# Skipping tensor-engine work for unused routed blocks: hidden transpose and placeholder semaphore increments

A Trainium2 kernel in raw Bass, reviewed for correctness before it was run.

## The reference

~~~python
import numpy as np
import jax
import jax.numpy as jnp
def _softmax(x, axis=-1):
    return jax.nn.softmax(x, axis=axis)
def _gelu(x):
    return jax.nn.gelu(x, approximate=True)
def _silu(x):
    return jax.nn.silu(x)
def _sigmoid(x):
    return jax.nn.sigmoid(x)
def _layernorm(x, axis=-1, eps=1e-05):
    m = jnp.mean(x, axis=axis, keepdims=True)
    v = jnp.var(x, axis=axis, keepdims=True)
    return (x - m) / jnp.sqrt(v + eps)
def _scatter_add(tgt, idx, src, axis=0):
    return tgt.at[idx].add(src)
def _segment_sum(src, seg, n):
    return jax.ops.segment_sum(src, seg, n)
kernel_name = 'mk_xattn_ffn_d1_seqx_r4_c8221f'
def setup_inputs(seed: int=0):
    np.random.seed(seed)
    _w = jnp.asarray
    def _rec_inputs():
        import jax
        import jax.numpy as jnp
        _rk = jax.random.key(seed)
        x = -0.000125 + 0.9999 * jax.random.normal(jax.random.fold_in(_rk, 1), (8, 256, 512), jnp.float32)
        _lenS = 256 - jax.random.randint(jax.random.fold_in(_rk, 7), (8,), 0, max(1, 256 // 4) + 1, jnp.int32)
        _lenS2 = 256 - jax.random.randint(jax.random.fold_in(_rk, 8), (8,), 0, max(1, 256 // 4) + 1, jnp.int32)
        _ctx_2048P = jax.random.normal(jax.random.fold_in(_rk, 11), (8, 16, 512), jnp.float32)
        _ctx_2048c = jax.random.dirichlet(jax.random.fold_in(_rk, 511), 0.3 * jnp.ones((16,), jnp.float32), (8, 256))
        _ctx_2048t = jnp.einsum('bsk,bkd->bsd', _ctx_2048c, _ctx_2048P)
        _ctx_2048t = _ctx_2048t * jax.lax.rsqrt(jnp.mean(jnp.square(_ctx_2048t)) + 1e-12) * 0.953939
        ctx_2048 = 0.00139358 + 0.999369 * (_ctx_2048t + 0.3 * jax.random.normal(jax.random.fold_in(_rk, 611), (8, 256, 512), jnp.float32))
        return (x, ctx_2048)
    x, ctx_2048 = _rec_inputs()
    def _L0_xattn_setup():
        import jax, jax.numpy as jnp
        import numpy as np
        key = jax.random.key(seed)
        k = jax.random.split(key, 6)
        B, S, D, NKV = (4, 1024, 512, 64)
        inv = D ** (-0.5)
        return {'x': jax.random.normal(k[0], (B, S, D), jnp.float32), 'W_qkv': jax.random.normal(k[1], (3 * D, D), jnp.float32) * inv, 'W_o': jax.random.normal(k[2], (D, D), jnp.float32) * inv, 'beta_q': jnp.array(1.0, jnp.float32), 'beta_k': jnp.array(1.0, jnp.float32), 'gate': jnp.array(0.0, jnp.float32), 'log_tau': jnp.array(0.0, jnp.float32), 'K_mem': jax.random.normal(k[3], (B, NKV, D), jnp.float32), 'V_mem': jax.random.normal(k[4], (B, NKV, D), jnp.float32), 'clip_k': 54}
    _L0_xattn_all = _L0_xattn_setup()
    _L0_xattn_in = {k: v for k, v in _L0_xattn_all.items() if k in ('W_qkv', 'W_o', 'beta_q', 'beta_k', 'gate', 'log_tau')}
    del _L0_xattn_all
    def _L0_ffn_setup():
        import jax, jax.numpy as jnp
        import numpy as np
        from jax import lax
        H = 512
        I = 352
        E = 16
        TOP_K = 6
        IS = 2 * I
        def _swiglu(x, w13_, w2_):
            gu = x @ w13_.T
            g, u = jnp.split(gu, 2, axis=-1)
            return jax.nn.silu(g) * u @ w2_.T
        key = jax.random.key(seed)
        ks = jax.random.split(key, 6)
        return {'hidden_states': jax.random.normal(ks[0], (1, 512, H), jnp.float32), 'gate_w': jax.random.normal(ks[1], (E, H), jnp.float32) * 0.02, 'w13': jax.random.normal(ks[2], (E, 2 * I, H), jnp.float32) * 0.02, 'w2': jax.random.normal(ks[3], (E, H, I), jnp.float32) * 0.02, 'sw13': jax.random.normal(ks[4], (2 * IS, H), jnp.float32) * 0.02, 'sw2': jax.random.normal(ks[5], (H, IS), jnp.float32) * 0.02}
    _L0_ffn_all = _L0_ffn_setup()
    _L0_ffn_in = {k: v for k, v in _L0_ffn_all.items() if k in ('gate_w', 'w13', 'w2', 'sw13', 'sw2')}
    del _L0_ffn_all
    return {'x': x, 'ctx_2048': ctx_2048, 'L0_xattn_W_qkv': _L0_xattn_in['W_qkv'], 'L0_xattn_W_o': _L0_xattn_in['W_o'], 'L0_xattn_beta_q': _L0_xattn_in['beta_q'], 'L0_xattn_beta_k': _L0_xattn_in['beta_k'], 'L0_xattn_gate': _L0_xattn_in['gate'], 'L0_xattn_log_tau': _L0_xattn_in['log_tau'], 'L0_ffn_gate_w': _L0_ffn_in['gate_w'], 'L0_ffn_w13': _L0_ffn_in['w13'], 'L0_ffn_w2': _L0_ffn_in['w2'], 'L0_ffn_sw13': _L0_ffn_in['sw13'], 'L0_ffn_sw2': _L0_ffn_in['sw2']}
def reference(x, ctx_2048, L0_xattn_W_qkv, L0_xattn_W_o, L0_xattn_beta_q, L0_xattn_beta_k, L0_xattn_gate, L0_xattn_log_tau, L0_ffn_gate_w, L0_ffn_w13, L0_ffn_w2, L0_ffn_sw13, L0_ffn_sw2):
    import jax
    import jax.numpy as jnp
    def _L0_xattn_ref(x, W_qkv, W_o, beta_q, beta_k, gate, log_tau, K_mem, V_mem, clip_k):
        import jax, jax.numpy as jnp
        import numpy as np
        D = x.shape[-1]
        scale = D ** (-0.5)
        qkv = x @ W_qkv.T
        Q = qkv[..., :D]
        alpha = jax.nn.sigmoid(gate)
        tau = jnp.exp(log_tau)
        coef = (alpha * beta_q + (1.0 - alpha) * beta_k) * scale * tau
        scores = coef * jnp.einsum('bsd,bnd->bsn', Q, K_mem)
        scores = scores - jnp.max(scores, axis=-1, keepdims=True)
        thr = jax.lax.top_k(scores, clip_k)[0][..., -1:]
        scores = jnp.where(scores < thr, -jnp.inf, scores)
        att = jax.nn.softmax(scores, axis=-1)
        out = jnp.einsum('bsn,bnd->bsd', att, V_mem)
        return out @ W_o.T
    def _L0_ffn_ref(hidden_states, gate_w, w13, w2, sw13, sw2):
        import jax, jax.numpy as jnp
        import numpy as np
        from jax import lax
        H = 512
        I = 352
        E = 16
        TOP_K = 6
        IS = 2 * I
        def _swiglu(x, w13_, w2_):
            gu = x @ w13_.T
            g, u = jnp.split(gu, 2, axis=-1)
            return jax.nn.silu(g) * u @ w2_.T
        B, S, Hd = hidden_states.shape
        x = hidden_states.reshape(-1, Hd)
        T = x.shape[0]
        scores = jax.nn.softmax(x @ gate_w.T, axis=-1)
        topk_w, topk_ids = lax.top_k(scores, TOP_K)
        topk_w = topk_w / (topk_w.sum(-1, keepdims=True) + 1e-20)
        combine = jnp.einsum('tk,tke->te', topk_w, jax.nn.one_hot(topk_ids, E, dtype=topk_w.dtype))
        def body(acc, ew):
            w13_e, w2_e, c_e = ew
            y = _swiglu(x, w13_e, w2_e)
            return (acc + c_e[:, None] * y, None)
        out, _ = lax.scan(body, jnp.zeros_like(x), (w13, w2, combine.T))
        out = out + _swiglu(x, sw13, sw2)
        return out.reshape(B, S, Hd)
    x = x + _L0_xattn_ref(_layernorm(x, axis=-1), L0_xattn_W_qkv, L0_xattn_W_o, L0_xattn_beta_q, L0_xattn_beta_k, L0_xattn_gate, L0_xattn_log_tau, ctx_2048, ctx_2048, 54)
    x = x + _L0_ffn_ref(_layernorm(x, axis=-1), L0_ffn_gate_w, L0_ffn_w13, L0_ffn_w2, L0_ffn_sw13, L0_ffn_sw2)
    return x
_drawn_inputs = setup_inputs
def setup_inputs(seed=0):
    import zlib
    import numpy as np
    out = dict(_drawn_inputs(seed))
    spreads = {}
    factors = {'L0_ffn_gate_w': 4.829, 'L0_ffn_w13': 3.842, 'L0_ffn_w2': 3.849}
    for name, (base, spread) in spreads.items():
        noise = np.random.default_rng([zlib.crc32(name.encode()), seed]).standard_normal(out[name].shape)
        drawn = base * np.exp(spread * noise) if base else spread * noise
        out[name] = jnp.asarray(drawn.astype(out[name].dtype))
    for name, factor in factors.items():
        out[name] = (out[name] * factor).astype(out[name].dtype)
    return out
~~~

## The kernel before

This version passed the check below.

Parts that the change does not touch are left out, as marked.

~~~python
from contextlib import ExitStack
import concourse.bass as bass
from concourse import mybir
F32 = mybir.dt.float32
F32R = mybir.dt.float32r
BF16 = mybir.dt.bfloat16
I32 = mybir.dt.int32
ALU = mybir.AluOpType
ACT = mybir.ActivationFunctionType
AX = mybir.AxisListType
P = 128
BATCH, SEQ, D = 8, 256, 512
KEEP = 54
TOKENS = BATCH * SEQ
TILES = TOKENS // P
TPB = SEQ // P
KC = D // P
NC = SEQ // P
EXPERTS, TOPK = 16, 6
INNER = 352
HC = 3
HPAD = HC * P
ROUTED = TOKENS * TOPK // P + EXPERTS
BLOCKS = TILES + ROUTED + TILES
SETS = EXPERTS + 2
W13 = KC * 2 * INNER
WSET = W13 + HC * D
SLOT = 2 * WSET
HALF_A = WSET - 2 * INNER - HC * D
SLOTS = 3
STEADY = 2
UNROLL = 4
READY = 3
RING = 12
EPS = 1e-5
SCALE = float(D) ** -0.5
ROUNDS = -(-KEEP // 8)
DVE_STEPS, ROUTER_STEPS = 36, 13
LOWEST = -3.0e38
SENTINEL, TAKEN = -1.0, -2.0
class Steps:
# ... lines 42 to 52 left out
    def enter(self, i, first, per):
        self.before, self.per, self.base, self.n = self.n, per, i * per + (self.n - first * per), 0
    def leave(self, count):
        assert self.n == self.per, f"{self.sem}: {self.n} steps in an iteration, not {self.per}"
        self.base, self.n = 0, self.before + count * self.per
def xattn_moe(nc, x, ctx_n, ctx_t, wq_t, wo_t, beta_q, beta_k, gate, log_tau, gate_w_t,
              w13, w2, sw13, sw2, out):
    with ExitStack() as stack:
        def sb(name, shape, dt=F32):
            return stack.enter_context(nc.sbuf_tensor(name, shape, dt))
        def sem(name):
            return stack.enter_context(nc.semaphore(name))
        xn2_dram = nc.dram_tensor("xn2_dram", [TOKENS, D], F32, kind="Internal")
        sorted_dram = nc.dram_tensor("sorted_dram", [ROUTED * P, D], F32, kind="Internal")
        y_dram = nc.dram_tensor("y_dram", [ROUTED * P, D], F32, kind="Internal")
# ... lines 68 to 193 left out
        ps = stack.enter_context(nc.psum_tensor("ps", [P, 8, 512], F32))
# ... lines 195 to 273 left out
        bx_hi = sem("bx_hi")
        bx_lo = sem("bx_lo")
        gu_mm = sem("gu_mm")
        silu_ready = sem("silu_ready")
        hid_ready = sem("hid_ready")
        ht_mm = sem("ht_mm")
        ht_hi = sem("ht_hi")
        ht_lo = sem("ht_lo")
        down_mm = sem("down_mm")
        y_taken = sem("y_taken")
        y_stored = [sem(f"y_stored{j}") for j in range(2)]
# ... lines 285 to 317 left out
        def _(sp):
# ... lines 319 to 338 left out
            def iteration(i):
# ... lines 340 to 345 left out
                    sp.wait_ge(cn_split, i * 2 + 2)
                    load_ctx_n(i + 1)
                if 0 <= i + 1 < ROUTED // 16 if isinstance(i, int) else True:
                    for half in range(2):
                        sp.dma_start(sorted_v[:, bass.ds(i * 16 + (half * 8 + 16), 8), :],
                                     zeros.unsqueeze(1).broadcast_to([P, 8, D])).then_inc(zero_filled, 16)
            def load_down(at, dn, e, done):
                for c in range(HC):
                    rows = P if c < HC - 1 else rest
                    sp.dma_start(at[0:rows, c * D:(c + 1) * D], dn[c * P:c * P + rows, e, :]).then_inc(done, 16)
            sp.wait_ge(zeros_made, 1)
            for i in range(-2, STEADY):
                iteration(i)
            sp.wait_ge(wqo_split, 2)
            sp.dma_start(stage[:, 0:HALF_A], sw13_v[:, 0, 0:HALF_A]).then_inc(set0_in[0], 16)
            with sp.Fori(STEADY, BATCH - 3) as i:
                iteration(i)
            iteration(BATCH - 3)
            iteration(BATCH - 2)
            sp.wait_ge(first_lo, 1)
            sp.wait_ge(pads_zeroed, 1)
            sp.dma_start(stage[:, 0:W13 - HALF_A], sw13_v[:, 0, HALF_A:W13]).then_inc(set0_in[1], 16)
            load_down(stage[:, W13 - HALF_A:WSET - HALF_A], sw2_v, 0, set0_in[1])
            iteration(BATCH - 1)
            def load_block(n, src, tile, j, free=True):
                if free:
                    sp.wait_ge(bx_mm, n - UNROLL + 1)
                sp.dma_start(xb[j], src[:, tile, :]).then_inc(xb_in[j], 16)
            sp.wait_ge(xt_mm, BATCH)
            sp.wait_ge(xn2_stored, 16 * (BATCH - 2))
            load_block(0, xn2_v, 0, 0, free=False)
            load_block(1, xn2_v, 1, 1, free=False)
            iteration(BATCH)
            sp.wait_ge(pads_zeroed, 2)
            sp.dma_start(raw[:, 0:W13], w13_v[:, 0, :]).then_inc(set1_in, 16)
            load_down(raw[:, W13:WSET], w2_v, 0, set1_in)
            iteration(BATCH + 1)
            sp.wait_ge(xn2_stored, 16 * BATCH)
            sp.wait_ge(x2_mm, BATCH)
            load_block(2, xn2_v, 2, 2, free=False)
            load_block(3, xn2_v, 3, 3, free=False)
            with sp.Fori(1, TILES // UNROLL) as g:
                for j in range(UNROLL):
                    n = g * UNROLL + j
                    sp.wait_ge(scattered[j], g * (16 * TOPK))
                    sp.nop(nofuse=True)
                    load_block(n, xn2_v, n, j)
            for j in range(UNROLL):
                sp.wait_ge(scattered[j], 16 * TOPK * TILES // UNROLL)
            with sp.Fori(4, 4 + 1) as g:
                for j in range(UNROLL):
                    load_block(g * UNROLL + j, sorted_v, g * UNROLL + (j - TILES), j)
            with sp.Fori(5, 4 + ROUTED // UNROLL) as g:
                for j in range(UNROLL):
                    n = g * UNROLL + j
                    load_block(n, sorted_v, n - TILES, j)
                    m = n - UNROLL
                    sp.wait_ge(y_taken, m + 1)
                    sp.dma_start(y_v[:, m - TILES, :], ys[j % 2]).then_inc(y_stored[j % 2], 16)
            for j in range(UNROLL):
                n, m = TILES + ROUTED + j, TILES + ROUTED - UNROLL + j
                load_block(n, xn2_v, j, j)
                sp.wait_ge(y_taken, m + 1)
                sp.dma_start(y_v[:, m - TILES, :], ys[j % 2]).then_inc(y_stored[j % 2], 16)
            with sp.Fori(1, TILES // UNROLL) as g:
                for j in range(UNROLL):
                    t = g * UNROLL + j
                    load_block(t + (TILES + ROUTED), xn2_v, t, j)
                    sp.wait_ge(row_added, (t + (1 - UNROLL)) * TOPK)
                    sp.dma_start(out_v[:, t - UNROLL, :], acc[:, t - UNROLL, :]).then_inc(out_stored, 16)
            for t in range(TILES - UNROLL, TILES):
                sp.wait_ge(row_added, (t + 1) * TOPK)
                sp.dma_start(out_v[:, t, :], acc[:, t, :]).then_inc(out_stored, 16)
            sp.wait_ge(out_stored, 16 * TILES)
        @block.tensor
        def _(pe):
            def scores(b):
                pe.wait_ge(q_lo, b + 1)
                pe.wait_ge(ct_split, b * 2 + 2)
                if within(b - 1):
                    pe.wait_ge(sc_taken, b)
                for t in range(TPB):
                    prods = [(q[:, c, t * P:(t + 1) * P], k[:, c, :])
                             for c in range(KC) for q, k in parts3(qt, ct)]
                    for n, (q, k) in enumerate(prods):
                        mm = pe.matmul(ps_sc[:, t, :], q, k, start=n == 0, stop=n == len(prods) - 1)
                mm.then_inc(sc_mm, 1)
            def transpose_x(b):
                pe.wait_ge(xn_ready, b * 2 + 2)
                if within(b - 1):
                    pe.wait_ge(xt_lo, b)
                for t in range(TPB):
                    for c in range(KC):
                        mm = pe.transpose(ps_xt[:, c, t * P:(t + 1) * P], xn[:, t, c * P:(c + 1) * P], ident[:, :])
                mm.then_inc(xt_mm, 1)
            def queries(b):
                if isinstance(b, int) and b == 0:
                    pe.wait_ge(wqo_split, 1)
                pe.wait_ge(xt_lo, b + 1)
                for j in range(KC):
                    prods = [(w[:, c, j * P:(j + 1) * P], a[:, c, :])
                             for c in range(KC) for w, a in parts3(wq, xt)]
                    for n, (w, a) in enumerate(prods):
                        mm = pe.matmul(ps_qo[:, j, :], w, a, start=n == 0, stop=n == len(prods) - 1)
                mm.then_inc(q_mm, 1)
            def transpose_probs(b):
                pe.wait_ge(probs_ready, b * 2 + 2)
                if within(b - 2):
                    pe.wait_ge(rexp_ready, b - 1)
                for t in range(TPB):
                    for c in range(NC):
                        mm = pe.transpose(ps_pt[:, c, t * P:(t + 1) * P], probs[:, t, c * P:(c + 1) * P], ident[:, :])
                mm.then_inc(pt_mm, 1)
            def attend(b):
                pe.wait_ge(pt_lo, b + 1)
                pe.wait_ge(cn_split, b * 2 + 2)
                for j in range(KC):
                    prods = [(v[:, c, j * P:(j + 1) * P], a[:, c, :])
                             for c in range(NC) for v, a in parts3(cn, pt)]
                    for n, (v, a) in enumerate(prods):
                        mm = pe.matmul(ps_qo[:, j, :], v, a, start=n == 0, stop=n == len(prods) - 1)
                mm.then_inc(o_mm, 1)
            def project(b):
                if isinstance(b, int) and b == 0:
                    pe.wait_ge(wqo_split, 2)
                pe.wait_ge(o_lo, b + 1)
                for t in range(TPB):
                    prods = [(o[:, c, t * P:(t + 1) * P], w[:, c, :])
                             for c in range(KC) for o, w in parts3(ot, wo)]
                    for n, (o, w) in enumerate(prods):
                        mm = pe.matmul(ps_y[t], o, w, start=n == 0, stop=n == len(prods) - 1)
                    mm.then_inc(y_mm, 1)
            def transpose_x2(b):
                pe.wait_ge(xn2_ready, b * 2 + 2)
                pe.wait_ge(x1_ready, b * 2 + 2)
                for t in range(TPB):
                    for c in range(KC):
                        mm = pe.transpose(ps_x2[:, c, t * P:(t + 1) * P], xn2[:, t, c * P:(c + 1) * P], ident[:, :])
                mm.then_inc(x2_mm, 1)
            def logits(b):
                pe.wait_ge(x2_taken, b + 1)
                for t in range(TPB):
                    for c in range(KC):
                        mm = pe.matmul(ps_lg[:, t, :], x2[:, c, t * P:(t + 1) * P], raw_gw[:, c, :],
                                       start=c == 0, stop=c == KC - 1)
                mm.then_inc(lg_mm, 1)
            def block_transpose(n, j):
                pe.wait_ge(xb_in[j], ((n - j) // UNROLL + 1) * 16 if isinstance(n, int)
                           else n * (16 // UNROLL) + (16 - j * (16 // UNROLL)))
                if not (isinstance(n, int) and n == 0):
                    pe.wait_ge(bx_lo, n)
                for c in range(KC):
                    mm = pe.transpose(ps_bx[:, c, :], xb[j][:, c * P:(c + 1) * P], ident[:, :])
                mm.then_inc(bx_mm, 1)
            def gate_up(n, j, off):
                pe.wait_ge(bx_lo, n + 1)
                for c in range(KC):
                    for part, (a, weights) in enumerate(((bx[j % 2][0], (0, WSET)), (bx[j % 2][1], (0,)))):
                        for half, bank in ((0, ps_g), (1, ps_u)):
                            for w in weights:
                                at = w + c * 2 * INNER + half * INNER
                                mm = pe.matmul(bank, a[:, c, :], slots[:, bass.ds(off + at, INNER)],
                                               start=c == 0 and part == 0 and w == 0,
                                               stop=c == KC - 1 and part == 1)
                mm.then_inc(gu_mm, 1)
            def hidden_transpose(n):
                pe.wait_ge(hid_ready, n + 1)
                if not (isinstance(n, int) and n == 0):
                    pe.wait_ge(ht_lo, n)
                for c in range(HC):
                    mm = pe.transpose(ps_ht[:, c, :], hid[:, c * P:(c + 1) * P], ident[:, :])
                mm.then_inc(ht_mm, 1)
            def down(n, j, off):
                pe.wait_ge(ht_lo, n + 1)
                if not (isinstance(n, int) and n < 2):
                    pe.wait_ge(y_taken, n - 1)
                for c in range(HC):
                    for part, (a, weights) in enumerate(((hth, (0, WSET)), (htl, (0,)))):
                        for w in weights:
                            at = w + W13 + c * D
                            mm = pe.matmul(ps_y[j % 2], a[:, c, :], slots[:, bass.ds(off + at, D)],
                                           start=c == 0 and part == 0 and w == 0,
                                           stop=c == HC - 1 and part == 1)
                mm.then_inc(down_mm, 1)
            def ranks():
                pe.wait_ge(sel_ready, BATCH)
                flat = sel[:, :, :].rearrange("p t e -> p (t e)")
                flat_rank = ps_rank.rearrange("p t e -> p (t e)")
                pe.matmul(flat_rank, upper[:, :], flat, start=True, stop=False)
                for t in range(TILES - 1):
                    rest = TILES - 1 - t
                    pe.matmul(ps_rank[:, t + 1:TILES, :], ones[:, :], sel[:, t:t + 1, :].broadcast_to([P, rest, EXPERTS]),
                              start=False, stop=False)
                mm = pe.matmul(flat_rank, upper[:, 0:1].broadcast_to([P, P]), flat, start=False, stop=True)
                mm.then_inc(rank_mm, 1)
                for t in range(TILES):
                    mm = pe.matmul(ps_tot, ones[:, :], sel[:, t, :], start=t == 0, stop=t == TILES - 1)
                mm.then_inc(rank_mm, 1)
            def slot_of(n):
                return pe.value_load(slot_tab[0:1, bass.ds(n, 1)], min_val=0, max_val=(SLOTS - 1) * SLOT)
            def if_used(used, n, product, ready, count, done):
                if used is None:
                    product()
                    return
                with pe.If(used > n):
                    product()
                with pe.Else():
                    pe.wait_ge(ready, count)
                    pe.nop(nofuse=True).then_inc(done, 1)
            def group(g, start=0, static=None, used=None):
                before = static if static is not None else slot_of(g * UNROLL - 1)
                for j in range(start, UNROLL):
                    n = g * UNROLL + j
                    here = static
                    if static is None:
                        here = slot_of(n)
                        sets = pe.value_load(ready_tab[0:1, bass.ds(n, 1)], min_val=READY, max_val=SETS - 1 + READY)
                    block_transpose(n + 1, (j + 1) % UNROLL)
                    hidden_transpose(n - 1)
                    if static is None:
                        pe.wait_ge(w_ready, sets)
                    if_used(used, n, lambda: gate_up(n, j, here), bx_lo, n + 1, gu_mm)
                    if_used(used, n - 1, lambda: down(n - 1, j - 1, before), ht_lo, n, down_mm)
                    before = here
            def iteration(i):
                if within(i - 1):
                    transpose_probs(i - 1)
                if within(i - 2):
                    transpose_x2(i - 2)
                if within(i + 2):
                    transpose_x(i + 2)
                if within(i + 1):
                    scores(i + 1)
                if within(i - 1):
                    attend(i - 1)
                if within(i - 2):
                    logits(i - 2)
                if isinstance(i, int) and i == BATCH:
                    block_transpose(0, 0)
                if within(i - 1):
                    project(i - 1)
                if within(i + 2):
                    queries(i + 2)
            pe.wait_ge(consts_made, 5)
            for i in range(-2, STEADY):
                iteration(i)
            with pe.Fori(STEADY, BATCH - 3) as i:
                iteration(i)
            for i in range(BATCH - 3, BATCH + 1):
                iteration(i)
            pe.wait_ge(first_lo, 2)
            gate_up(0, 0, 0)
            block_transpose(1, 1)
            transpose_x2(BATCH - 1)
            hidden_transpose(0)
            logits(BATCH - 1)
            block_transpose(2, 2)
            ranks()
            gate_up(1, 1, 0)
            down(0, 0, 0)
            group(0, start=2, static=0)
            with pe.Fori(1, TILES // UNROLL) as g:
                group(g, static=0)
            pe.wait_ge(tables_ready, 1)
            with pe.Fori(TILES // UNROLL, (TILES + ROUTED - EXPERTS) // UNROLL) as g:
                group(g)
            used = pe.value_load(used_end[0:1, 0:1], min_val=TILES + ROUTED - EXPERTS, max_val=TILES + ROUTED)
            with pe.Fori((TILES + ROUTED - EXPERTS) // UNROLL, (TILES + ROUTED) // UNROLL) as g:
                group(g, used=used)
            with pe.Fori((TILES + ROUTED) // UNROLL, BLOCKS // UNROLL - 1) as g:
                group(g)
            g = BLOCKS // UNROLL - 1
            last_slot = (SETS - 1) % SLOTS * SLOT
            for j in range(UNROLL):
                n = g * UNROLL + j
                if j + 1 < UNROLL:
                    block_transpose(n + 1, j + 1)
                hidden_transpose(n - 1)
                gate_up(n, j, last_slot)
                down(n - 1, j - 1, last_slot)
            hidden_transpose(BLOCKS - 1)
            down(BLOCKS - 1, UNROLL - 1, last_slot)
        @block.scalar
        def _(act):
            step = Steps(act, act_step)
            def hi(dst, src, done):
                act.activation(dst, src, ACT.Copy).then_inc(done, 1)
            def take_scores(b):
                act.wait_ge(sc_mm, b + 1)
                if within(b - 1):
                    act.wait_ge(sc_free, b * 2)
                act.activation(sc, ps_sc, ACT.Copy, scale=coef).then_inc(sc_taken, 1)
            def exponent(b, t):
                act.wait_ge(max_ready, b * 2 + (t + 1))
                if t == 0 and within(b - 1):
                    act.wait_ge(pt_mm, b)
                step.did(act.activation(shifted[:, t, :], sc[:, t, :], ACT.Identity, bias=negmax[:, t:t + 1]))
                step.order()
                act.activation(probs[:, t, :], shifted[:, t, :], ACT.Exp).then_inc(exp_ready, 1)
            def norm_apply(b, dst, rstd, shift, ready, done):
                act.wait_ge(ready, b + 1)
                for t in range(TPB):
                    act.activation(dst[:, t, :], acc[:, b * 2 + t, :], ACT.Identity, scale=rstd[:, t:t + 1],
                                   bias=shift[:, t:t + 1]).then_inc(done, 1)
            def ln1_apply(b):
                if within(b - 1):
                    act.wait_ge(xt_mm, b)
                norm_apply(b, xn, rstd1, shift1, ln1_rstd, xn_ready)
            def ln2_apply(b):
                if within(b - 1):
                    act.wait_ge(x2_mm, b)
                    act.wait_ge(xn2_stored, b * 16)
                norm_apply(b, xn2, rstd2, shift2, ln2_rstd, xn2_ready)
            def take_x2(b):
                act.wait_ge(x2_mm, b + 1)
                if within(b - 1):
                    act.wait_ge(lg_mm, b)
                hi(x2[:, :, :], ps_x2, x2_taken)
            def router_exp(b):
                act.wait_ge(rmax_ready, b + 1)
                for t in range(TPB):
                    last = act.activation(rexp[:, t, :], ps_lg[:, t, :], ACT.Exp, bias=rneg[:, t:t + 1])
                last.then_inc(rexp_ready, 1)
            def tokens_hi(n, j):
                act.wait_ge(bx_mm, n + 1)
                if not (isinstance(n, int) and n < 2):
                    act.wait_ge(gu_mm, n - 1)
                hi(bx[j % 2][0], ps_bx, bx_hi)
            def hidden_hi(n):
                act.wait_ge(ht_mm, n + 1)
                if not (isinstance(n, int) and n == 0):
                    act.wait_ge(down_mm, n)
                hi(hth, ps_ht, ht_hi)
            def gate_silu(n):
                act.wait_ge(gu_mm, n + 1)
                if not (isinstance(n, int) and n == 0):
                    act.wait_ge(hid_ready, n)
                act.activation(silu, ps_g, ACT.Silu).then_inc(silu_ready, 1)
            def next_hi_piece(piece):
                if piece == 0:
                    act.wait_ge(set1_in, 16 + HC * 16)
                src, high, _ = split_piece(1, piece)
                hi(high, src, next_hi)
            def iteration(i):
                if within(i - 2):
                    ln2_apply(i - 2)
                if within(i - 1):
                    act.wait_ge(pt_mm, i)
                    if within(i - 2):
                        act.wait_ge(o_mm, i - 1)
                    hi(pt[0], ps_pt, pt_hi)
                if within(i - 2):
                    take_x2(i - 2)
                if within(i + 2):
                    act.wait_ge(xt_mm, i + 3)
                    if within(i + 1):
                        act.wait_ge(q_mm, i + 2)
                    hi(xt[0], ps_xt, xt_hi)
                if isinstance(i, int) and i == -2:
                    hi_of_wo_and_coef()
                if within(i):
                    exponent(i, 0)
                    exponent(i, 1)
                if within(i + 1):
                    take_scores(i + 1)
                if within(i - 1):
                    act.wait_ge(o_mm, i)
                    if within(i - 2):
                        act.wait_ge(y_mm, i * 2 - 2)
                    hi(ot[0], ps_qo, o_hi)
                if isinstance(i, int) and i == BATCH:
                    tokens_hi(0, 0)
                if within(i - 2):
                    router_exp(i - 2)
                if within(i + 3):
                    ln1_apply(i + 3)
                if within(i + 2):
                    act.wait_ge(q_mm, i + 3)
                    if within(i + 1):
                        act.wait_ge(sc_mm, i + 2)
                    hi(qt[0], ps_qo, q_hi)
            def hi_of_wo_and_coef():
                act.wait_ge(small_in, 16 * 5)
                act.activation(cf[:, 0:1], scal[:, 2:3], ACT.Exp, scale=-1.0)
                act.activation(cf[:, 1:2], scal[:, 3:4], ACT.Exp).then_inc(coef_exp, 1)
                act.wait_ge(wo_in, 16)
                hi(wo[0], raw_o, wqo_hi)
                act.wait_ge(coef_ready, 1)
            act.wait_ge(wq_in, 16)
            hi(wq[0], raw_q, wqo_hi)
            ln1_apply(0)
            for i in range(-2, STEADY):
                iteration(i)
            with act.Fori(STEADY, BATCH - 3) as i:
                step.enter(i, STEADY, TPB)
                iteration(i)
                step.leave(BATCH - 3 - STEADY)
            def first_hi_half(half):
                act.wait_ge(set0_in[half], 16 + half * HC * 16)
                src, high, _ = split_piece(0, half)
                hi(high, src, first_hi)
            first_hi_half(0)
            iteration(BATCH - 3)
            iteration(BATCH - 2)
            iteration(BATCH - 1)
            first_hi_half(1)
            iteration(BATCH)
            def group(g, start=0, last=False):
                for j in range(start, UNROLL):
                    n = g * UNROLL + j
                    if not (last and j == UNROLL - 1):
                        tokens_hi(n + 1, j + 1)
                    hidden_hi(n - 1)
                    gate_silu(n)
                    if start:
                        next_hi_piece(j)
            gate_silu(0)
            ln2_apply(BATCH - 1)
            act.wait_ge(y_mm, TILES)
            tokens_hi(1, 1)
            take_x2(BATCH - 1)
            hidden_hi(0)
            router_exp(BATCH - 1)
# ... lines 769 to 778 left out
        def _(dve):
            step = Steps(dve, dve_step)
            rstep = Steps(dve, router_step)
            def lo(dst, src, high, ready, count, done):
                dve.wait_ge(ready, count)
                dve.tensor_tensor(dst, src, f32(high), ALU.subtract).then_inc(done, 1)
            def norm_stats(b, stats, mv, ve, negm, out_sem):
                step.order()
# ... lines 787 to 880 left out
            def router_weights(b, part):
                here = sel[:, bass.ds(b * 2, 2), :]
                rstep.order()
                if part == 0:
                    rstep.did(dve.tensor_scalar(rsum[:, :], rwsum[:, :], 1e-20, None, ALU.add))
                    rstep.did(dve.tensor_scalar(here, rq[:, :, 0:EXPERTS], TAKEN, None, ALU.is_equal))
                elif part == 1:
                    rstep.did(dve.reciprocal(rwrec[:, :], rsum[:, :]))
                    rstep.did(dve.tensor_tensor(rexp[:, :, :], rp[:, :, 0:EXPERTS], here, ALU.mult))
                else:
                    dve.tensor_tensor(comb[:, bass.ds(b * 2, 2), :], rexp[:, :, :],
# ... lines 892 to 977 left out
            def tokens_lo(n, j):
                lo(bx[j % 2][1], ps_bx, bx[j % 2][0], bx_hi, n + 1, bx_lo)
            def hidden_lo(n):
                lo(htl, ps_ht, hth, ht_hi, n + 1, ht_lo)
            def hidden(n):
                dve.wait_ge(silu_ready, n + 1)
                if not (isinstance(n, int) and n == 0):
                    dve.wait_ge(ht_mm, n)
                dve.tensor_tensor(hid[:, 0:INNER], silu, ps_u, ALU.mult).then_inc(hid_ready, 1)
            def add_tile(n, j, t):
                dve.wait_ge(down_mm, n + 1)
                dve.tensor_tensor(acc[:, t, :], ps_y[j % 2], acc[:, t, :], ALU.add).then_inc(y_taken, 1)
            def take_y(n, j, stores):
                dve.wait_ge(down_mm, n + 1)
                if stores is not None:
                    dve.wait_ge(y_stored[j % 2], stores)
# ... lines 994 to 1153 left out
            with dve.Fori(first + 1, (TILES + ROUTED) // UNROLL) as g:
                for j in range(UNROLL):
                    n = g * UNROLL + j
                    front(n, j)
                    m = (j - 1) % UNROLL
                    done = (g - first) * 2 + (m // 2 if j else m // 2 - 2)
                    take_y(n - 1, m, done * 16)
            n = TILES + ROUTED
            front(n, 0)
# ... lines 1163 to 1178 left out
        def _(pool):
# ... lines 1180 to 1188 left out
            def split_ctx_n(b):
# ... lines 1190 to 1195 left out
                pool.tensor_tensor(cn[1], raw_cn, f32(cn[0]), ALU.subtract).then_inc(cn_split, 1)
            def root(b, var, ve, negm, rstd, shift, done):
                pool.wait_ge(var, b + 1)
                step.did(pool.tensor_tensor(rstd[:, :], ve[:, :], neghalf[:, :], ALU.pow))
                step.order()
                pool.tensor_tensor(shift[:, :], negm[:, :], rstd[:, :], ALU.mult).then_inc(done, 1)
            def root1(b):
                if within(b - 1):
# ... lines 1204 to 1288 left out
            load_weights(w13_v, w2_v, 2)
            pool.wait_ge(down_mm, TILES)
            split_into(3, 0)
            load_weights(w13_v, w2_v, 3)
            pool.wait_ge(tables_ready, 1)
            with pool.Fori(0, 4) as m:
                step.enter(m, 0, SLOTS)
                for s in range(SLOTS):
                    n = m * SLOTS + (4 + s)
                    done = pool.value_load(end_tab[0:1, bass.ds(m * SLOTS + s, 1)], min_val=TILES + 1, max_val=TILES + ROUTED)
                    pool.wait_ge(down_mm, done)
                    split_into(n, (4 + s) % SLOTS * SLOT)
                    load_weights(w13_v, w2_v, n)
                step.leave(4)
            for n in (16, 17):
                done = pool.value_load(end_tab[0:1, n - 4:n - 3], min_val=TILES + 1, max_val=TILES + ROUTED)
                pool.wait_ge(down_mm, done)
                split_into(n, n % SLOTS * SLOT)
                if n == 16:
# ... lines 1308 to 1329 left out
def kernel(**inputs):
# ... lines 1331 to 1359 left out
    args = [nc.dram_tensor(k, v.shape, _mybir.dt.from_np(v.dtype), kind="ExternalInput").ap()
            for k, v in arrays.items()]
    args.append(nc.dram_tensor("out", (TOKENS, D), _mybir.dt.float32, kind="ExternalOutput").ap())
# ... lines 1363 to 1366 left out
~~~

## The change

The routed part reserves 112 block places, but the expert counts fill fewer, so the last 16 places may hold blocks without tokens. The change extends the existing skip of the gate/up and down products to the hidden transpose, so an unused block costs the tensor engine only its token transpose. In the skipped branch a bare nop raises the semaphore that the product would have raised. The other engines keep their unconditional schedule, and in a skipped branch the tensor engine no longer waits for inputs it does not use.

~~~diff
--- before.py
+++ after.py
@@ -542,16 +542,15 @@
                     mm = pe.matmul(ps_tot, ones[:, :], sel[:, t, :], start=t == 0, stop=t == TILES - 1)
                 mm.then_inc(rank_mm, 1)
             def slot_of(n):
                 return pe.value_load(slot_tab[0:1, bass.ds(n, 1)], min_val=0, max_val=(SLOTS - 1) * SLOT)
-            def if_used(used, n, product, ready, count, done):
+            def if_used(used, n, product, done):
                 if used is None:
                     product()
                     return
                 with pe.If(used > n):
                     product()
                 with pe.Else():
-                    pe.wait_ge(ready, count)
                     pe.nop(nofuse=True).then_inc(done, 1)
             def group(g, start=0, static=None, used=None):
                 before = static if static is not None else slot_of(g * UNROLL - 1)
                 for j in range(start, UNROLL):
@@ -560,13 +559,13 @@
                     if static is None:
                         here = slot_of(n)
                         sets = pe.value_load(ready_tab[0:1, bass.ds(n, 1)], min_val=READY, max_val=SETS - 1 + READY)
                     block_transpose(n + 1, (j + 1) % UNROLL)
-                    hidden_transpose(n - 1)
+                    if_used(used, n - 1, lambda: hidden_transpose(n - 1), ht_mm)
                     if static is None:
                         pe.wait_ge(w_ready, sets)
-                    if_used(used, n, lambda: gate_up(n, j, here), bx_lo, n + 1, gu_mm)
-                    if_used(used, n - 1, lambda: down(n - 1, j - 1, before), ht_lo, n, down_mm)
+                    if_used(used, n, lambda: gate_up(n, j, here), gu_mm)
+                    if_used(used, n - 1, lambda: down(n - 1, j - 1, before), down_mm)
                     before = here
             def iteration(i):
                 if within(i - 1):
                     transpose_probs(i - 1)
~~~

## The check

The check is the build for the chip, then a run in the instruction-level simulator with its race detector on. The run must end, and the outputs must be finite and agree with the reference within bounds. The ways it can end:

A. it passes
B. a data race: two accesses to the same memory (SBUF, PSUM or DRAM) that nothing orders, a PSUM bank conflict among them
C. a semaphore race: a wait that different increments can meet, or an increment or clear that is not ordered with a wait and can change what the wait sees
D. deadlock or hang: instructions wait on each other for ever, whether the build finds the cycle, the simulator stops, or the run times out
E. NaN or inf turns up in an output or on the way
F. wrong values: finite, but they differ from the reference by more than the check allows
G. a read of memory that was never written or still holds another tile's data, or an access out of bounds
H. the build refuses the kernel: no space, an operand or instruction that the hardware rules do not allow, or a check of the builder such as low-precision accumulation
I. the chip stops the program with an error

## The review, before the run

**Range and counts.** `TILES` is 16, `ROUTED` is 112 and `BLOCKS` is 144, so the conditional loop covers n = 112..127. The 12288 assignments fill at least 96 blocks, plus up to one partly filled block per expert. Block 127 is therefore certainly unused, and about eight blocks probably are, so the Else branch runs. Each block still gives one increment of `ht_mm`, `gu_mm` and `down_mm` on either branch, so totals match and no wait starves. The lambdas are called at once, so they bind the current `n`, `j` and `before`.

**Edges of the range.** At n = 112 the test `used > 111` always holds, since `min_val` is 112. At n = 128 `group(g)` runs without `used`. `hidden_transpose(127)` is then real and waits for `hid_ready` 128 and `ht_lo` 127. That keeps `gate_up(128)` behind the last reads of `ps_g` and `ps_u`, and the write of `ps_ht` behind `hidden_lo(126)`.

**Stale reads.** For unused blocks `hidden_hi` and `hidden_lo` re-read `ps_ht` from the last real transpose. It is written and finite, and those block results are not used. No shape, dtype or space changes.

**What orders the nop increments.** A nop is a sequencer instruction. The Trainium skill's "PSUM — Partial Sum Buffer" page says that its increment can fire once earlier matmuls are dispatched, before they complete. Each nop thus needs a wait or an explicit drain proving that the previous real increment of its semaphore has landed. Let u be `used`, say 120.

- `gu_mm`: the first nop is in trip 120. It follows the real `hidden_transpose(119)`, whose `wait_ge(hid_ready, 120)` passes only after `hidden(119)`, hence after `gate_up(119)`. The deleted `bx_lo` wait repeated the one in `block_transpose(n + 1)`. Ordered.
- `ht_mm`: the first nop is in trip 121. The real `down(119)` before it waits for `ht_lo` 120, which needs `ht_mm` 120. Ordered.
- `down_mm`: the real `down(119)` closes trip 120 and raises `down_mm` to 120 when its last matmul completes. The first nop is in trip 121. Between them stand `block_transpose(122)`, waiting on `xb_in` and `bx_lo` 122, and `w_ready`. `bx_lo` 122 comes from `tokens_hi(121)`, which waits for `bx_mm` 122 and `gu_mm` 120. None of these proves that `down(119)` has finished.

The deleted wait did prove it. `ht_lo` 121 needs `hidden_hi(120)`, and that contains `act.wait_ge(down_mm, n)` with n = 120. The unconditional `hidden_transpose(120)` fed the same chain.

**Consequence.** While the nine matmuls of `down(119)` run, `down_mm` is 119. The nop can make it 120. `take_y(119)` waits for exactly 120 and then reads `ps_y[1]`, still being accumulated. `hidden_hi(120)` also waits for 120 and overwrites `hth`, which `down(119)` reads. One wait can be met by either of two unordered increments, one from the matmul and one from the nop. The data hazards follow from that wait.

**What could save it.** If the simulator retires a PE nop only after earlier matmuls, all increments are in order and no other hazard appears. The old Else branch carefully carried its own wait, which suggests that the order is not free. The lines of `front` are not shown, but tokens, then hidden, then `take_y` is the likely order. `take_y(119)` then comes after `tokens_lo(121)`, so `bx_lo` cannot cover it.

**Numerics and deadlock.** Arithmetic for used blocks is unchanged, and waits were only removed, so no new cycle arises.

**Least trusted place:** the bare `pe.nop(nofuse=True).then_inc(done, 1)` for `down_mm` in the trip after the first unused block.

Chances: A 18%, B 13%, C 61%, D 2%, E 1%, F 3%, G 1%, H 1%, I 0%.
Forecast: C

## The result

The version failed with a semaphore race.

~~~text
SemaphoreRace: PE (I-3462) increments semaphore 184:down_mm from 121 to 122 and is not ordered after DVE (I-6589)'s wait for it >= 121, which can be met by PE (I-3239) (incremented it to 121) and also by this update: on hardware the wait may pass after either.
~~~

## The repair

A later version passed the same check. Against the failing version:

~~~diff
--- before.py
+++ after.py
@@ -537,40 +537,41 @@
                     pe.matmul(ps_rank[:, t + 1:TILES, :], ones[:, :], sel[:, t:t + 1, :].broadcast_to([P, rest, EXPERTS]),
                               start=False, stop=False)
                 mm = pe.matmul(flat_rank, upper[:, 0:1].broadcast_to([P, P]), flat, start=False, stop=True)
                 mm.then_inc(rank_mm, 1)
                 for t in range(TILES):
                     mm = pe.matmul(ps_tot, ones[:, :], sel[:, t, :], start=t == 0, stop=t == TILES - 1)
                 mm.then_inc(rank_mm, 1)
             def slot_of(n):
                 return pe.value_load(slot_tab[0:1, bass.ds(n, 1)], min_val=0, max_val=(SLOTS - 1) * SLOT)
-            def if_used(used, n, product, done):
+            def if_used(used, n, product, ready, count, done):
                 if used is None:
                     product()
                     return
                 with pe.If(used > n):
                     product()
                 with pe.Else():
+                    pe.wait_ge(ready, count)
                     pe.nop(nofuse=True).then_inc(done, 1)
             def group(g, start=0, static=None, used=None):
                 before = static if static is not None else slot_of(g * UNROLL - 1)
                 for j in range(start, UNROLL):
                     n = g * UNROLL + j
                     here = static
                     if static is None:
                         here = slot_of(n)
                         sets = pe.value_load(ready_tab[0:1, bass.ds(n, 1)], min_val=READY, max_val=SETS - 1 + READY)
                     block_transpose(n + 1, (j + 1) % UNROLL)
-                    if_used(used, n - 1, lambda: hidden_transpose(n - 1), ht_mm)
+                    hidden_transpose(n - 1)
                     if static is None:
                         pe.wait_ge(w_ready, sets)
-                    if_used(used, n, lambda: gate_up(n, j, here), gu_mm)
-                    if_used(used, n - 1, lambda: down(n - 1, j - 1, before), down_mm)
+                    if_used(used, n, lambda: gate_up(n, j, here), hid_ready, n, gu_mm)
+                    if_used(used, n - 1, lambda: down(n - 1, j - 1, before), ht_lo, n, down_mm)
                     before = here
             def iteration(i):
                 if within(i - 1):
                     transpose_probs(i - 1)
                 if within(i - 2):
                     transpose_x2(i - 2)
                 if within(i + 2):
                     transpose_x(i + 2)
                 if within(i + 1):
~~~

## Which parts matter

Each of these was run through the same check:

- the repair without its part at lines 553 to 553 (from `pe.nop(nofuse=True).then_inc(done, 1)`) of the failing version: failed with a semaphore race, as before

## Why

**The fault.** The change deleted `pe.wait_ge(ready, count)` from the `Else` branch of `if_used`. What remains is `pe.nop(nofuse=True).then_inc(done, 1)`. For `down_mm`, nothing then holds the nop until the previous block's increment has been seen.

**The numbers in the message.** The conditional loop has n = 112..127, and the place for `down(n - 1)` in trip n raises `down_mm` to n.

- The increment to 121 belongs to block 120 and is issued in trip 121.
- The increment from 121 to 122 belongs to block 121 and is issued in trip 122.
- The DVE wait for at least 121 matches `dve.wait_ge(down_mm, n + 1)` in `take_y` for block 120.

A real `down(121)` would first wait for `ht_lo` 122. The unordered increment therefore fits the nop, with `used` at most 121.

**What precedes the nop in trip 122.**

- `block_transpose(123)` waits for `xb_in` and `bx_lo` 123. `bx_lo` 123 comes from `tokens_lo(122)`, fed by `tokens_hi(122)`, which waits for `bx_mm` 123 and `gu_mm` 121.
- `hidden_transpose(121)` is skipped, so its waits are skipped too.
- `w_ready` concerns the weights.
- `gate_up(122)` is skipped.

None of these depends on `down_mm` reaching 121 or on `take_y` of block 120 having passed its wait. If block 120 is the last real one, its nine matmuls may still be running while the counter is 120. The nop can then lift it to 121 and release `take_y`. The same wait can thus be met by either update, which is what the tool says.

**What the deleted wait did.** In trip 122 it asked for `ht_lo` 122. That comes from `hidden_lo(121)`, which waits for `hidden_hi(121)`, and that contains `act.wait_ge(down_mm, n)` with n = 121. The nop was therefore behind the increment to 121. `hidden_lo(121)` also runs on DVE. The lines of `front` are left out, but the order of the scalar engine's `group` suggests it comes after `take_y` of block 120.

**The repair.** The restored `pe.wait_ge(ready, count)` is the deciding line. The repair without it failed with a semaphore race again, although that run had the unconditional `hidden_transpose(n - 1)`. This agrees with the counts: `hidden_transpose(121)` waits for `hid_ready` 122 and `ht_lo` 121, and neither needs `down_mm` beyond 120. The parameters `ready, count` and the arguments `ht_lo, n` carry the wait. It is a cure, because it makes the nop depend on the previous increment.

The choice of `hid_ready, n` for `gate_up`, in place of the earlier `bx_lo, n + 1`, is not what removes the fault. The version before the change passed with `bx_lo`, and `hidden_transpose(n - 1)` already waits for `hid_ready` n.

**Not settled.** No run restores only the wait and keeps the hidden transpose conditional, so it is unknown whether the nops on `ht_mm` and `gu_mm` would pass then. The value of `used` is not printed. The message fits `used` = 121 best. The partial run does not name its semaphore.

## On a chip

The fault could show, if block 120 is a real block: the Trainium skill's "PSUM — Partial Sum Buffer" page says that a nop's increment can fire once earlier matmuls are dispatched, before they complete. `take_y`, whose read is among the lines left out, could then read `ps_y[0]` while `down(120)` still accumulates there, which the same page describes as a bank collision with wrong data; no chip run is shown.

## The review in hindsight

The review was right in letter, semaphore and mechanism. The deciding step was to ask of each nop what proves that the previous real increment of the same semaphore has landed, and to find for `down_mm` that "None of these proves that `down(119)` has finished." It took `used` as 120 for example; the message gives the same picture one block later. It also named the deleted wait as the proof, through `act.wait_ge(down_mm, n)` in `hidden_hi`, and the partial run, which drops that line for both products, agrees.

Two places were thinner. The sentence "The unconditional `hidden_transpose(120)` fed the same chain" could suggest that the transpose was itself a guard. Its own waits are for `hid_ready` of its block and `ht_lo` of the block before, and the run with the transpose restored but no wait still failed. The verdict "Ordered" for `gu_mm` and `ht_mm` was worked out only for the first nop of each, not for the nops that follow in later trips, and no run tests those alone.

## What to carry to other kernels

When work is skipped and a nop raises the semaphore in its place, the waits inside the skipped work disappear too. For each such increment behind real work, find a wait or an explicit drain that proves the previous increment of the same semaphore has landed, and check it with numbers at the trip where real work turns into skipped work. A nop behind matmuls in one queue is no such proof: by the Trainium skill's "PSUM — Partial Sum Buffer" page its increment follows dispatch, not completion. A wait that looks unneeded because its data is unused may still be what orders the counter.
